# Audio transformer layer: pooled windows, orthogonalised attention, routed expert feed-forward

A Trainium2 kernel in raw Bass, and a series of changes to it. Each change is traced through the code, then its result is given.

The kernel pools audio into 94 windows, projects them, attends over orthogonalised head matrices and applies a feed-forward network whose hidden-layer weights are chosen per pair of batch entries. Most phases walk 16 chunks of four pairs, with two slots in many buffers picked by the chunk's parity; helpers such as `staggered` peel the first chunks in Python and run most of the others in a `Fori`. Each phase opens a block with one instruction stream per engine that it uses, and counting semaphores order TensorE, ScalarE, VectorE, Pool and the DMAs. In `orthogonalise` the VectorE stream is a mostly serial chain: `step` increments `dve_step` and waits for its own count, while `count` only increments. That chain eliminates an augmented matrix `aug` without pivoting, scales the result into `rows`, and reduces `rows` column by column to find signs.

## The inputs

The reference program's inputs, by name, type and shape:

~~~text
x: float32 [128, 64, 750]
L0_tok_w: float32 [1, 64]
L0_tok_b: float32 [1]
L0_attn_w_qkv: float32 [192, 64]
L0_attn_b_qkv: float32 [192]
L0_attn_w_proj: float32 [64, 64]
L0_attn_b_proj: float32 [64]
L0_attn_scale: float32 []
L0_attn_riem_scale: float32 []
L0_attn_grassman_scale: float32 []
L0_attn_bn_gamma: float32 [24]
L0_attn_bn_beta: float32 [24]
L0_attn_bn_mean: float32 [24]
L0_attn_bn_var: float32 [24]
L0_attn_conv_w: float32 [8, 24]
L0_attn_conv_b: float32 [8]
L0_ffn_route_id: int32 [64]
L0_ffn_Wi: float32 [128, 64]
L0_ffn_bi: float32 [128]
L0_ffn_Wr: float32 [2, 16, 128, 128]
L0_ffn_br: float32 [2, 16, 128]
L0_ffn_Ws: float32 [2, 1, 128, 128]
L0_ffn_bs: float32 [2, 1, 128]
L0_ffn_Wo: float32 [64, 128]
L0_ffn_bo: float32 [64]
~~~

## The kernel

This version passes the check below. Parts that the changes do not touch are left out, as marked.

~~~python
from contextlib import ExitStack
import numpy as np
import concourse.bass as bass
import concourse.mybir as mybir
F32 = mybir.dt.float32
BF16 = mybir.dt.bfloat16
I32 = mybir.dt.int32
ALU = mybir.AluOpType
ACT = mybir.ActivationFunctionType
AX = mybir.AxisListType
B, C, T = 128, 64, 750
WIN = 8
N = (T + WIN - 1) // WIN
NP = 96
TP = N * WIN
H, D = 8, 8
PAIRS = B // 2
NT, NTAU = 6, 12
HID, EXP, LAYERS = 128, 16, 2
GP = 16
NG = PAIRS // GP
CP = 4
NCH = PAIRS // CP
HALF = TP // 2
LN_EPS = 1e-5
BN_EPS = 1e-5
def raw(ap, offset, pattern):
    return bass.AP(ap.tensor, offset, pattern)
# ... lines 29 to 35 left out
def constants(nc, p, x_g, x_in, ps_score, k):
    sem = nc.semaphore
    with ExitStack() as ctx:
# ... lines 39 to 43 left out
        upper = ctx.enter_context(nc.sbuf_tensor("upper", [128, 1], F32))
        mask4 = ctx.enter_context(nc.sbuf_tensor("mask4", [128, 4], F32))
        bn_rows = ctx.enter_context(nc.sbuf_tensor("bn_rows", [128, 4, 24], F32))
        dot_sum = ctx.enter_context(nc.sbuf_tensor("dot_sum", [128, 1], F32))
        w_in = ctx.enter_context(nc.sbuf_tensor("w_in", [128, 4, 64], F32))
        wi_in = ctx.enter_context(nc.sbuf_tensor("wi_in", [128, 64], F32))
        wo_in = ctx.enter_context(nc.sbuf_tensor("wo_in", [64, 128], F32))
        bias_in = ctx.enter_context(nc.sbuf_tensor("bias_in", [35, 128], F32))
# ... lines 52 to 54 left out
        route_f = ctx.enter_context(nc.sbuf_tensor("route_f", [1, 5, PAIRS], F32))
        ps_t = ctx.enter_context(nc.psum_tensor("ps_t", [128, 2, 512], F32))
        block = ctx.enter_context(nc.Block())
        LOADS = []
        marks = {}
        @block.sync
        def _(sp):
            def load(dst, src):
                sp.dma_start(dst, src).then_inc(param_in, 16)
                LOADS.append(1)
            load(cols[:], p["columns"])
            load(w_in[:], p["square"])
            load(k["bias_row"][:].rearrange("n b f -> n (b f)"), raw(p["rows"], 0, [[0, NP], [1, 2 * 3 * C]]))
            load(k["bo_row"][:].rearrange("n b f -> n (b f)"), raw(p["rows"], 2 * 3 * C, [[0, N], [1, 2 * C]]))
            load(bn_rows[:].rearrange("p n f -> p (n f)"), raw(p["rows"], 2 * 4 * C, [[0, 128], [1, 4 * 3 * H]]))
            load(wi_in[:, :], p["Wi"])
            load(wo_in[:, :], p["Wo"])
            load(bias_in[:, :], p["biases"])
            load(k["route_in"][:, :], p["route_id"])
            sp.wait_ge(param_in, 16 * len(LOADS))
# ... lines 75 to 78 left out
            def step(ins):
                nonlocal done
                done += 1
                ins.then_inc(pool_step, 1)
                pool.wait_ge(pool_step, done)
# ... lines 84 to 120 left out
            def step(ins):
                nonlocal done
                done += 1
                ins.then_inc(dve_step, 1)
                dve.wait_ge(dve_step, done)
# ... lines 126 to 194 left out
        def _(act):
            act.wait_ge(param_in, 16 * n_loads)
            for g in range(2):
                load_group(act, p["x"], x_g, x_in, g, g)
            act.wait_ge(dve_step, marks["bn"])
            act.activation(bn_rows[:, 3, :], bn_rows[:, 3, :], ACT.Sqrt).then_inc(act_step, 1)
            act.activation(bn_col[:, :, 1], bn_col[:, :, 1], ACT.Sqrt).then_inc(act_step, 1)
        @block.tensor
        def _(pe):
            pe.wait_ge(param_in, 16 * n_loads)
            pe.wait_ge(pool_step, marks["score_w"])
            for s in range(4):
                mm = pe.transpose(ps_t[0:64, 0, s * 128:s * 128 + 128], w_in[:, s, :], k["ident"][:])
            mm = pe.transpose(ps_t[0:64, 1, 0:128], wi_in[:, :], k["ident"][:])
            for s in range(4):
                mm = pe.matmul(ps_t[64:128, 0, s * 128:s * 128 + 128], w_in[:, s, :], k["ident"][:], start=True, stop=True)
            mm.then_inc(pe_step, 1)
            pe.matmul(ps_t[64:128, 1, 0:128], wi_in[:, :], k["ident"][:], start=True, stop=True)
            pe.transpose(ps_t[:, 1, 128:192], wo_in[:, :], k["ident"][0:64, 0:64])
            pe.transpose(ps_t[:, 1, 192:227], bias_in[0:35, :], k["ident"][0:35, 0:35]).then_inc(pe_step, 1)
            pe.wait_ge(dve_step, marks["x"])
            for n in range(GP):
                score_pair(pe, x_g, x_in, ps_score, k, 0, n, 0)
GROUP_LOADS = GP // 4
# ... lines 219 to 226 left out
def pool_windows(nc, x, x_g, x_in, ps_score, tokens, k):
    sem = nc.semaphore
    HP = GP // 2
    with ExitStack() as ctx:
# ... lines 231 to 233 left out
        soft = ctx.enter_context(nc.sbuf_tensor("soft", [64, N // 2, WIN], F32))
        rest = ctx.enter_context(nc.sbuf_tensor("rest", [64, HALF], F32))
        mid = ctx.enter_context(nc.sbuf_tensor("mid", [64, HALF], BF16))
        stat = ctx.enter_context(nc.sbuf_tensor("stat", [64, 3, N // 2], F32))
        parts = ctx.enter_context(nc.sbuf_tensor("parts", [128, 2, 2, HALF], BF16))
        w_odd = ctx.enter_context(nc.sbuf_tensor("w_odd", [128, 2, TP], F32))
        prod = ctx.enter_context(nc.sbuf_tensor("prod", [128, 2, 2, TP], F32))
        ps_spread = ctx.enter_context(nc.psum_tensor("ps_spread", [128, 4, 512], F32))
        block = ctx.enter_context(nc.Block())
        flat = soft[:].rearrange("p w k -> p (w k)")
        AHEAD = [range(2 * n, 2 * n + 2) if n < HP else range(0) for n in range(GP)]
        def halves(view):
            return view.rearrange("p (a t) -> p a t", a=2)
        @block.sync
        def _(sp):
            with sp.Fori(1, NG // 2) as n:
                for a in range(2):
                    load_group(sp, x, x_g, x_in, 2 * n + a, a, (s["even_done"], s["odd_done"]))
# ... lines 252 to 258 left out
        def _(pe):
# ... lines 260 to 263 left out
            def group(g, a, twin, has_next):
# ... lines 265 to 268 left out
                for n in range(GP):
                    pe.wait_ge(s["odd_out" if n % 2 else "even_done"], g * HP + n // 2)
                    for half in range(2):
                        for part in range(2):
# ... lines 273 to 280 left out
        def parted(eng, i, a, part):
# ... lines 282 to 284 left out
            if part == "rest":
                eng.wait_ge(s["hi_done"], i + 1)
                eng.tensor_tensor(rest[:], flat, parts[0:64, a, 0, :], ALU.subtract).then_inc(s["rest_done"], 1)
            if part == "mid":
                eng.wait_ge(s["rest_done"], i + 1)
# ... lines 290 to 292 left out
            if part == "lo":
                eng.wait_ge(s["mid_done"], i + 1)
                eng.tensor_tensor(parts[0:64, a, 1, :], rest[:], mid[:], ALU.subtract).then_inc(s["lo_done"], 1)
        @block.scalar
        def _(act):
# ... lines 298 to 309 left out
            def group(g, a, twin, has_next):
                for n in range(HP):
                    act.wait_ge(s["spread_done"], g * GP + 2 * n + 2)
                    if not (isinstance(g, int) and g == 0 and n < 2):
                        act.wait_ge(s["odd_done"], g * HP + n - 1)
                    act.activation(halves(w_odd[:, n % 2, :]), ps_spread[:, 2:4, 0:HALF], ACT.Copy).then_inc(s["odd_out"], 1)
                    if has_next:
                        for part in {3: (0, 1), 4: (2,), 5: (3,)}.get(n, ()):
# ... lines 318 to 326 left out
        def _(pool):
            def group(g, a, twin, has_next):
                for n in range(HP):
                    pool.wait_ge(s["odd_out"], g * HP + n + 1)
                    if not (isinstance(g, int) and g == 0 and n < 2):
                        pool.wait_ge(s["odd_pooled"], g * HP + n - 1)
# ... lines 333 to 346 left out
        def _(dve):
            def softmax(i, part):
                def over(view):
                    return view.unsqueeze(2).broadcast_to([64, N // 2, WIN])
                if part == 0:
                    dve.wait_ge(s["scores_out"], i + 1)
                    dve.tensor_reduce(stat[:, 0, :], soft[:], AX.X, ALU.max).then_inc(s["maxima"], 1)
                    dve.wait_ge(s["maxima"], i + 1)
                    dve.tensor_tensor(soft[:], soft[:], over(stat[:, 0, :]), ALU.subtract).then_inc(s["shifted"], 1)
                if part == 1:
                    dve.wait_ge(s["exps"], i + 1)
                    dve.tensor_reduce(stat[:, 1, :], soft[:], AX.X, ALU.add).then_inc(s["sums_done"], 1)
                    dve.wait_ge(s["sums_done"], i + 1)
                    dve.reciprocal(stat[:, 2, :], stat[:, 1, :]).then_inc(s["inv_done"], 1)
# ... lines 361 to 383 left out
def span(c, n):
    return slice(c * n, c * n + n) if isinstance(c, int) else bass.ds(c * n, n)
def two_stages(eng, count, first, second, order):
# ... lines 387 to 401 left out
    alone(second, 1, count - 1, 1, count // 2 - 1)
def staggered(eng, count, stages):
    last = max(lag for lag, _ in stages)
    def edge(c):
        for lag, part in stages:
            if 0 <= c - lag < count:
                part(c - lag, (c - lag) % 2)
    peeled = max(2, last + last % 2)
    for c in range(peeled):
        edge(c)
    with eng.Fori(peeled // 2, count // 2) as twice:
        for parity in range(2):
            for lag, part in stages:
                part(2 * twice + parity - lag, (parity - lag) % 2)
    for c in range(count, count + last):
        edge(c)
def later(c, behind):
    return not isinstance(c, int) or c >= behind
def centre(nc, x_cm, xc, rstd_t, width, k, o_cm=None):
    sem = nc.semaphore
    tag = "c1_" if o_cm is not None else "c0_"
    with ExitStack() as ctx:
        names = "added proj_done mean_done centered squared var_done std_done rstd_done turned"
        s = {n: ctx.enter_context(sem(tag + n)) for n in names.split()}
        sq = ctx.enter_context(nc.sbuf_tensor(tag + "sq", [128, 2, CP, width], F32))
        std = ctx.enter_context(nc.sbuf_tensor(tag + "std", [width, B], F32))
        rstd = ctx.enter_context(nc.sbuf_tensor(tag + "rstd", [width, B], F32))
        ps_proj = ctx.enter_context(nc.psum_tensor(tag + "proj", [128, 2, 512], F32))
        ps_mean = ctx.enter_context(nc.psum_tensor(tag + "mean", [128, 2, 512], F32))
        ps_var = ctx.enter_context(nc.psum_tensor(tag + "var", [width, 512], F32))
        ps_turn = ctx.enter_context(nc.psum_tensor(tag + "turn", [128, 512], F32))
        block = ctx.enter_context(nc.Block())
        W = CP * width
        def part_of(t, c):
            return t[:, span(c, CP), 0:width]
        def rows(bank):
            return bank.rearrange("p (r m) -> p r m", r=CP)
        @block.tensor
        def _(pe):
# ... lines 441 to 444 left out
            def mean(c, a):
                pe.wait_ge(s["added"], 1 if o_cm is None else c + 1)
                if later(c, 2):
                    pe.wait_ge(s["centered"], c - 1)
# ... lines 449 to 460 left out
        def _(act):
            def square(c, a):
                act.wait_ge(s["centered"], c + 1)
                if later(c, 2):
                    act.wait_ge(s["var_done"], c - 1)
                act.activation(sq[:, a], part_of(xc, c), ACT.Square).then_inc(s["squared"], 1)
            staggered(act, NCH, [(0, square)])
            act.wait_ge(s["var_done"], NCH)
            act.activation(std[:], ps_var[:, 0:B], ACT.Sqrt, bias=k["ln_eps"][0:width, 0:1]).then_inc(s["std_done"], 1)
        @block.vector
        def _(dve):
            def add(c, a):
                dve.wait_ge(s["proj_done"], c + 1)
                dve.scalar_tensor_tensor(out=part_of(x_cm, c), in0=rows(ps_proj[:, a, 0:W]), scalar=k["proj_bias"],
                                         in1=part_of(x_cm, c), op0=ALU.add, op1=ALU.add).then_inc(s["added"], 1)
            def subtract(c, a):
                dve.wait_ge(s["mean_done"], c + 1)
                if o_cm is not None:
                    dve.wait_ge(s["added"], c + 1)
                dve.tensor_tensor(part_of(xc, c), part_of(x_cm, c), rows(ps_mean[:, a, 0:W]), ALU.subtract).then_inc(s["centered"], 1)
            if o_cm is None:
                dve.tensor_copy(x_cm[:, :, N:NP], x_cm[:, :, N - 2:N]).then_inc(s["added"], 1)
# ... lines 483 to 488 left out
def mask_rstd(pool, rstd_t, rstd_of, rstd_done, masked, width, k):
    def mask(c, a):
        if later(c, 2):
            pool.wait_ge(rstd_done, c - 1)
        pool.tensor_tensor(rstd_of[:, a], rstd_t[:, 0:width].unsqueeze(1).broadcast_to([128, CP, width]),
                           k["pair_mask"][:, span(c, CP)].unsqueeze(2).broadcast_to([128, CP, width]), ALU.mult).then_inc(masked, 1)
    staggered(pool, NCH, [(0, mask)])
def project(nc, xc, rstd_t, gram, v_dram, top_dram, k):
    sem = nc.semaphore
    with ExitStack() as ctx:
# ... lines 499 to 507 left out
        rstd_of = ctx.enter_context(nc.sbuf_tensor("rstd_of", [128, 2, CP, NP], F32))
        xn = ctx.enter_context(nc.sbuf_tensor("xn", [128, 2, CP, NP], F32))
        tok = ctx.enter_context(nc.sbuf_tensor("tok", [96, 2, CP, 2, 192], F32))
        ps_rstd = ctx.enter_context(nc.psum_tensor("ps_rstd", [128, 512], F32))
        ps_tok = ctx.enter_context(nc.psum_tensor("ps_tok", [96, CP, 512], F32))
        ps_gram = ctx.enter_context(nc.psum_tensor("ps_gram", [128, 512], F32))
        block = ctx.enter_context(nc.Block())
        W = CP * NP
        def flat(view):
            return view.rearrange("p r m -> p (r m)")
        @block.sync
        def _(sp):
            def store(c, a):
                sp.wait_ge(tok_out, CP * (c + 1))
                sp.dma_start(v_dram[bass.ds(c * 2 * CP, 2 * CP)].rearrange("b m f -> m b f"),
                             tok[:, a].rearrange("p r b f -> p (r b) f")[:, :, 128:192]).then_inc(stored[a], 16)
                sp.dma_start(top_dram[bass.ds(c * 2 * CP, 2 * CP)].rearrange("b m f -> m b f"),
                             tok[0:8, a].rearrange("p r b f -> p (r b) f")[:, :, 0:128]).then_inc(stored[a], 16)
            with sp.Fori(0, (NCH) // 2) as twice:
                c = twice * 2
                store(c, 0)
                store(c + 1, 1)
            for a in range(2):
                sp.wait_ge(stored[a], 32 * NCH // 2)
        @block.tensor
        def _(pe):
# ... lines 534 to 556 left out
        def _(pool):
            mask_rstd(pool, rstd_t, rstd_of, rstd_done, masked, NP, k)
        @block.scalar
        def _(act):
            def keep(c, a):
                act.wait_ge(xn_done, c + 1)
                act.activation(xc[:, span(c, CP), :], xn[:, a], ACT.Copy).then_inc(xn_kept, 1)
            def grams_out(c, a):
                act.wait_ge(gram_done, c + 1)
                act.activation(gram[:, span(c, 2 * CP), :], ps_gram[:, 0:256].rearrange("p (b e) -> p b e", e=32), ACT.Copy).then_inc(gram_out, 1)
            staggered(act, NCH, [(0, keep), (2, grams_out)])
        @block.vector
        def _(dve):
            def normed(c, a):
                dve.wait_ge(rstd_done, c + 1)
                if later(c, 2):
                    dve.wait_ge(tok_done, CP * (c - 1))
                    dve.wait_ge(xn_kept, c - 1)
                dve.tensor_tensor(xn[:, a], xc[:, span(c, CP), :], ps_rstd[:, 0:W].rearrange("p (r m) -> p r m", r=CP),
                                  ALU.mult).then_inc(xn_done, 1)
            def rows_out(c, a):
                if later(c, 2):
                    dve.wait_ge(stored[a], 16 * (c - a))
                    dve.wait_ge(gram_done, c - 1)
                for r in range(CP):
                    dve.wait_ge(tok_done, CP * c + r + 1)
                    dve.tensor_tensor(tok[:, a, r].rearrange("p b f -> p (b f)"), ps_tok[:, r, 0:384],
                                      k["bias_row"][:].rearrange("p b f -> p (b f)"), ALU.add).then_inc(tok_out, 1)
            staggered(dve, NCH, [(0, normed), (1, rows_out)])
def orthogonalise(nc, p, gram, m_t, top_dram, xn, q_cm, k_cm, k):
    sem = nc.semaphore
    KH = 2 * H
    with ExitStack() as ctx:
# ... lines 590 to 601 left out
        wr_in = ctx.enter_context(nc.sbuf_tensor("wr_in", [128, LAYERS, EXP + 1, HID], F32))
        aug = ctx.enter_context(nc.sbuf_tensor("aug", [128, KH, D, 3 * D], F32))
        top = ctx.enter_context(nc.sbuf_tensor("top", [128, D, KH, D], F32))
        rows = ctx.enter_context(nc.sbuf_tensor("head_rows", [128, KH, D, D], F32))
        prods = ctx.enter_context(nc.sbuf_tensor("prods", [128, KH, D, D], F32))
        prods_t = ctx.enter_context(nc.sbuf_tensor("prods_t", [128, KH, D - 1, D], F32))
        piv = ctx.enter_context(nc.sbuf_tensor("piv", [128, KH], F32))
        inv_piv = ctx.enter_context(nc.sbuf_tensor("inv_piv", [128, KH], F32))
        fac = ctx.enter_context(nc.sbuf_tensor("fac", [128, KH, D], F32))
        diag = ctx.enter_context(nc.sbuf_tensor("diag", [128, KH, D], F32))
        rs = ctx.enter_context(nc.sbuf_tensor("rs", [128, KH, D], F32))
        newton = ctx.enter_context(nc.sbuf_tensor("newton", [128, KH, D], F32))
        sign = ctx.enter_context(nc.sbuf_tensor("sign", [128, KH, D], F32))
        wq = ctx.enter_context(nc.sbuf_tensor("wq", [128, H, D, D], F32))
        m_sum = ctx.enter_context(nc.sbuf_tensor("m_sum", [128, D, 2, H, D], F32))
        ps_turn = ctx.enter_context(nc.psum_tensor("ps_turn", [128, 8, 512], F32))
        block = ctx.enter_context(nc.Block())
        marks = {}
        @block.sync
        def _(sp):
            sp.dma_start(top[:].rearrange("p n k d -> p (n k d)"), top_dram.rearrange("b m f -> b (m f)")).then_inc(top_in, 16)
            for l in range(LAYERS):
                sp.dma_start(wr_in[:, l, EXP, :], p["Ws"][l, 0]).then_inc(experts_in[l], 16)
                sp.dma_start(wr_in[:, l, 0:EXP, :], p["Wr"][l].rearrange("e o i -> o e i")).then_inc(experts_in[l], 16)
        @block.gpsimd
        def _(pool):
            pool.wait_ge(aug_zero, 1)
            for i in range(D):
                pool.memset(aug[:, :, i, D + i], 1.0).then_inc(aug_zero, 1)
        @block.scalar
        def _(act):
            def queries_keys(c, a):
                for s, out in enumerate((q_cm, k_cm)):
                    act.wait_ge(qk_done, 2 * c + s + 1)
                    act.activation(out[:, span(c, CP), :], ps_turn[:, 4 + 2 * a + s, 0:CP * NP].rearrange("p (r m) -> p r m", r=CP),
                                   ACT.Identity, bias=k["qkv_bias"][:, s:s + 1]).then_inc(qk_out, 1)
            act.wait_ge(top_in, 16)
            act.activation(aug[:, :, :, 2 * D:3 * D], top[:].rearrange("p n k d -> p k d n"), ACT.Copy).then_inc(top_turned, 1)
            staggered(act, NCH, [(0, queries_keys)])
            act.wait_ge(dve_step, DIAG_STEP)
            act.activation(rs[:], diag[:], ACT.Sqrt).then_inc(roots, 1)
            for n, (l, lo, hi) in enumerate(EXPERT_BANKS):
                act.wait_ge(experts_done, n + 1)
                act.activation(k["ffn_w"][:, lo:hi, l, 0:HID], ps_turn[:, 4 + n % 4, 0:HID * (hi - lo)].rearrange("p (e f) -> p e f", f=HID),
                               ACT.Copy).then_inc(experts_out, 1)
        @block.vector
        def _(dve):
            done = 0
            def count(ins):
                nonlocal done
                done += 1
                ins.then_inc(dve_step, 1)
            def step(ins):
                count(ins)
                dve.wait_ge(dve_step, done)
            def tt(out, a, b, op):
                step(dve.tensor_tensor(out, a, b, op))
            dve.memset(aug[:, :, :, D:2 * D], 0.0).then_inc(aug_zero, 1)
            dve.wait_ge(aug_zero, 1 + D)
            for n in range(2):
                dve.wait_ge(turned, n + 1)
                step(dve.tensor_copy(aug[:].rearrange("p k i c -> p (k i) c")[:, :, 4 * n:4 * n + 4].rearrange("p a e -> p e a"),
                                     ps_turn[:, n, :].rearrange("p (e a) -> p e a", e=4)))
            dve.wait_ge(top_turned, 1)
            for j in range(D - 1):
                left = D - 1 - j
                step(dve.reciprocal(inv_piv[:], aug[:, :, j, j]))
                tt(fac[:, :, 0:left], aug[:, :, j + 1:D, j], inv_piv[:].unsqueeze(2).broadcast_to([128, KH, left]), ALU.mult)
                places = ((slice(j + 1, j + 1 + D), prods), (slice(2 * D, 3 * D), prods_t))
                for place, product in places:
                    count(dve.tensor_tensor(product[:, :, 0:left, :], fac[:, :, 0:left].unsqueeze(3).broadcast_to([128, KH, left, D]),
                                            aug[:, :, j, place].unsqueeze(2).broadcast_to([128, KH, left, D]), ALU.mult))
                dve.wait_ge(dve_step, done)
                for place, product in places:
                    count(dve.tensor_tensor(aug[:, :, j + 1:D, place], aug[:, :, j + 1:D, place], product[:, :, 0:left, :], ALU.subtract))
                dve.wait_ge(dve_step, done)
            step(dve.tensor_copy(diag[:], aug[:].rearrange("p k i c -> p k (i c)")[:, :, 0:D * 3 * D:3 * D + 1]))
            assert done == DIAG_STEP
            dve.wait_ge(roots, 1)
            step(dve.reciprocal(rs[:], rs[:]))
            tt(newton[:], rs[:], rs[:], ALU.mult)
            tt(newton[:], newton[:], diag[:], ALU.mult)
            step(dve.tensor_scalar(newton[:], newton[:], -0.5, 1.5, ALU.mult, ALU.add))
            tt(rs[:], rs[:], newton[:], ALU.mult)
            tt(rows[:], aug[:, :, :, 2 * D:3 * D].rearrange("p k d n -> p k n d"), rs[:].unsqueeze(2).broadcast_to([128, KH, D, D]), ALU.mult)
            for j in range(D):
                left = D - 1 - j
                step(dve.tensor_scalar(sign[:, :, j], rows[:, :, j, j], 0.0, -2.0, ALU.is_ge, ALU.mult))
                if not left:
                    break
                step(dve.scalar_tensor_tensor(out=piv[:], in0=rows[:, :, j, j], scalar=-1.0, in1=sign[:, :, j], op0=ALU.add, op1=ALU.subtract))
                step(dve.reciprocal(inv_piv[:], piv[:]))
                tt(fac[:, :, 0:left], rows[:, :, j + 1:D, j], inv_piv[:].unsqueeze(2).broadcast_to([128, KH, left]), ALU.mult)
                tt(prods[:, :, 0:left, 0:left], fac[:, :, 0:left].unsqueeze(3).broadcast_to([128, KH, left, left]),
                   rows[:, :, j, j + 1:D].unsqueeze(2).broadcast_to([128, KH, left, left]), ALU.mult)
                tt(rows[:, :, j + 1:D, j + 1:D], rows[:, :, j + 1:D, j + 1:D], prods[:, :, 0:left, 0:left], ALU.subtract)
            step(dve.tensor_scalar(sign[:], sign[:], 1.0, None, ALU.add))
            tt(sign[:], sign[:], rs[:], ALU.mult)
            tt(sign[:, 0:H, :], sign[:, 0:H, :], sign[:, H:KH, :], ALU.mult)
            tt(wq[:], aug[:, 0:H, :, D:2 * D], sign[:, 0:H, :].unsqueeze(3).broadcast_to([128, H, D, D]), ALU.mult)
            m_view = m_sum[:, :, 0].rearrange("p d h e -> p h d e")
            for j in range(D - 1, -1, -1):
                n = j + 1
                out = m_view if j == D - 1 else prods[:, 0:H, 0:n, 0:n]
                tt(out, wq[:, :, j, 0:n].unsqueeze(3).broadcast_to([128, H, n, n]),
                   aug[:, H:KH, j, D:D + n].unsqueeze(2).broadcast_to([128, H, n, n]), ALU.mult)
                if j < D - 1:
                    tt(m_view[:, :, 0:n, 0:n], m_view[:, :, 0:n, 0:n], prods[:, 0:H, 0:n, 0:n], ALU.add)
            step(dve.tensor_copy(m_sum[:, :, 1].rearrange("p d h e -> p d (h e)"), m_sum[:, :, 0].rearrange("p d h e -> p d (h e)")))
            marks["m"] = done
            for n in range(2):
                dve.wait_ge(m_turned, n + 1)
                for b in range(2):
                    q = slice(64 * b, 64 * b + 64)
                    step(dve.tensor_copy(m_t[q, :, 4 * n:4 * n + 4].rearrange("p i d -> p d i"),
                                         ps_turn[q, 2 + n, :].rearrange("p (d i b) -> p d i b", d=4, b=2)[:, :, :, b]))
        @block.tensor
        def _(pe):
# ... lines 720 to 730 left out
            staggered(pe, NCH, [(0, queries_keys)])
            pe.wait_ge(qk_out, 2 * NCH)
            for n, (l, lo, hi) in enumerate(EXPERT_BANKS):
                pe.wait_ge(experts_in[l], 32)
# ... lines 735 to 748 left out
                mm.then_inc(experts_done, 1)
            pe.wait_ge(dve_step, marks["m"])
            for d in range(D):
                mm = pe.transpose(ps_turn[:, 2 + d // 4, 128 * (d % 4):128 * (d % 4) + 128],
# ... lines 753 to 755 left out
EXPERT_BANKS = [(l, EXP, EXP + 1) for l in range(LAYERS)] + [(l, e, e + 4) for l in range(LAYERS) for e in range(0, EXP, 4)]
DIAG_STEP = 2 + 6 * (D - 1) + 1
def attend(nc, q_cm, k_cm, m_t, o_cm, v_dram, k):
    sem = nc.semaphore
    N2 = 2 * N
    with ExitStack() as ctx:
# ... lines 762 to 765 left out
        def sb(name, shape):
            return ctx.enter_context(nc.sbuf_tensor(name, shape, F32))
# ... lines 768 to 782 left out
        ps_dot = ctx.enter_context(nc.psum_tensor("ps_dot", [128, 2, 512], F32))
        ps_a = ctx.enter_context(nc.psum_tensor("ps_a", [128, 3, 512], F32))
        ps_x = ctx.enter_context(nc.psum_tensor("ps_x", [128, 512], F32))
        ps_b = ctx.enter_context(nc.psum_tensor("ps_b", [128, 512], F32))
        ps_o = ctx.enter_context(nc.psum_tensor("ps_o", [128, 512], F32))
# ... lines 788 to 795 left out
        @block.sync
        def _(sp):
            def load(i, a):
                if not isinstance(i, int):
                    sp.wait_ge(s["v_ready"], i - 1)
                for b in range(2):
                    src = v_dram[span(2 * i + b, 1)].rearrange("b (mj mi t) f -> mi mj (b t f)", mi=2, t=NT)
                    for mi in range(2):
                        sp.dma_start(v_rep[64 * mi:64 * mi + 64, a, b, :], src[mi].unsqueeze(0).broadcast_to([8, 8, NT * C])).then_inc(v_in[a], 16)
            load(0, 0)
            load(1, 1)
            with sp.Fori(1, (PAIRS) // 2) as twice:
                i = twice * 2
                load(i, 0)
                load(i + 1, 1)
        @block.gpsimd
        def _(pool):
            def build(i, a, n):
                pool.tensor_tensor(m_blk[:, a], m_t[:, span(i, 1), :].broadcast_to([128, 16, D]),
                                   k["mask16"][:].unsqueeze(2).broadcast_to([128, 16, D]), ALU.mult).then_inc(s["m_ready"], 1)
                if not (isinstance(i, int) and i < 2):
                    pool.wait_ge(s["keys_used"], i - 1)
# ... lines 818 to 823 left out
                for mi in range(2):
                    pool.tensor_tensor(k_mix[:, a, :, mi], key[:, NT * mi:NT * mi + NT].unsqueeze(2).broadcast_to([128, NT, H, 8]),
                                       k["conv1"].unsqueeze(1).unsqueeze(3).broadcast_to([128, NT, H, 8]), ALU.mult).then_inc(s["keys_ready"], 1)
                pool.wait_ge(s["kt_out"], i + 1)
                blocked(1, k_turn[:, a].rearrange("p (mj tau) -> p tau mj", tau=NTAU)).then_inc(s["turned_ready"], 1)
# ... lines 829 to 876 left out
            def step(i, a, has_prev, has_next):
                prev = i - 1
                pe.wait_ge(s["q_ready"], i + 1)
                pe.wait_ge(s["keys_ready"], 3 * (i + 1))
                pe.wait_ge(s["turned_ready"], i + 1)
                for g in range(6):
                    j, mi = divmod(g, 2)
                    if has_prev or g >= 2:
                        pe.wait_ge(s["squared"], 6 * i + g - 1)
                    for t in (2 * j, 2 * j + 1):
                        mm = pe.matmul(ps_dot[:, g % 2, N2 * (t % 2):N2 * (t % 2) + N2],
                                       k_blk[:, a, mi * NT + t].rearrange("p k h m -> p (k h m)"), q_z[:, a, :], start=True, stop=True)
                    mm.then_inc(s["dots_done"], 1)
                    if has_prev and g == 0:
                        soft(prev, 1 - a, 0)
                    if has_prev and g == 2:
                        soft(prev, 1 - a, 1)
                    if has_next and g == 3:
                        turn_keys(i + 1, 1 - a)
                if has_prev:
                    pe.wait_ge(s["sub_done"], prev + 1)
                for j in range(3):
                    for t in (2 * j, 2 * j + 1):
                        mm = pe.matmul(ps_a[:, j, N2 * (t % 2):N2 * (t % 2) + N2], k_mix[:, a, t].rearrange("p q o m -> p (q o m)"),
                                       q_z[:, a, :], start=(t % 2 == 0), stop=False, skip_group_check=True)
                    if j == 2:
                        mm.then_inc(s["keys_used"], 1)
                    for mi in range(2):
                        pe.wait_ge(s["squared"], 6 * i + 2 * j + mi + 1)
                        mm = pe.matmul(ps_a[64 * mi:64 * mi + 64, j, 0:2 * N2], k["mix_w"][:], sq[:, 2 * j + mi, :],
                                       start=False, stop=True, skip_group_check=True)
                mm.then_inc(s["mixed"], 1)
                if has_prev:
                    soft(prev, 1 - a, 2)
# ... lines 911 to 929 left out
            def step(i, a, has_prev, has_next):
                for g in range(6):
                    if has_prev and g == 0:
                        act.wait_ge(s["mixed"], i)
                    act.wait_ge(s["dots_done"], 6 * i + g + 1)
                    act.activation(sq[:, g, :], ps_dot[:, g % 2, 0:2 * N2], ACT.Square).then_inc(s["squared"], 1)
                    if has_prev and g == 2:
                        shift_out(i - 1)
                    if has_next and g == 3:
                        turned_out(i + 1, 1 - a)
                if has_prev:
                    exps(i - 1)
# ... lines 942 to 946 left out
        def _(dve):
# ... lines 948 to 954 left out
            def maxima(prev):
                dve.wait_ge(s["mixed"], prev + 1)
                dve.wait_ge(s["max_turned"], prev)
                dve.tensor_reduce(top[:], ps_a[:, :, 0:2 * N2].rearrange("p j (t n) -> p n j t", t=2), AX.XY, ALU.max).then_inc(s["max_done"], 1)
                dve.wait_ge(s["max_turned"], prev + 1)
                dve.tensor_reduce(top16[:].rearrange("p b m o -> p (b m o)"), ps_x[0:N, 0:256].rearrange("p (q m) -> p q m", m=8),
# ... lines 961 to 963 left out
                dve.tensor_tensor(top_e[:], top16[:, :, 0].unsqueeze(3).broadcast_to([N, 2, H, 8]),
                                  top16[:, :, 1].unsqueeze(3).broadcast_to([N, 2, H, 8]), ALU.max).then_inc(s["max_ready"], 1)
            def output(i):
                dve.wait_ge(s["av_done"], i + 1)
# ... lines 968 to 970 left out
            def shifted(prev, first=False):
                dve.wait_ge(s["max_out"], prev + 1)
                dve.wait_ge(s["av_done"], prev)
                dve.tensor_tensor(prob[:].rearrange("p (j t) n -> p j t n", t=2), ps_a[:, :, 0:2 * N2].rearrange("p j (t n) -> p j t n", t=2),
                                  shift[:].unsqueeze(1).unsqueeze(1).broadcast_to([128, 3, 2, N2]), ALU.subtract).then_inc(s["sub_done"], 1)
            def sums_of(prev):
                dve.wait_ge(s["exp_done"], prev + 1)
                dve.tensor_reduce(sums[:, 0, :], prob[:, 0:4, :].rearrange("p t n -> p n t"), AX.X, ALU.add)
                dve.tensor_tensor(sums[:, 1, :], prob[:, 4, :], prob[:, 5, :], ALU.add).then_inc(s["sum_done"], 1)
            def step(i, a, has_prev, has_next):
                if has_prev:
                    maxima(i - 1)
                if has_next:
                    queries(i + 1, 1 - a)
                if has_prev:
                    shifted(i - 1)
                    if has_prev == "two":
                        output(i - 2)
                    sums_of(i - 1)
# ... lines 990 to 1005 left out
LAYER_BANKS = (4, 5, 1, 2)
def feed_forward(nc, h1, xc, rstd_t, out, k):
    sem = nc.semaphore
    with ExitStack() as ctx:
# ... lines 1010 to 1013 left out
        def sb(name, shape):
            return ctx.enter_context(nc.sbuf_tensor(name, shape, F32))
        rstd_of = sb("f_rstd_of", [128, 2, CP, N])
        h1_of = sb("h1_of", [128, 2, CP, N])
        xn = sb("f_xn", [128, 2, CP, N])
        hid = sb("hid", [128, 3, CP, 2, N])
        w_sel = sb("w_sel", [128, 2, CP, LAYERS, HID + 1])
        rows = sb("rows", [N, 2, CP, 2 * C])
        ps = ctx.enter_context(nc.psum_tensor("ps_f", [128, 8, 512], F32))
        block = ctx.enter_context(nc.Block())
        W = CP * N
        def flat(view):
            return view.rearrange("p r m -> p (r m)")
        @block.sync
        def _(sp):
            def store(c, a):
                sp.wait_ge(s["row_out"], c + 1)
                sp.dma_start(out[span(c, 2 * CP)].rearrange("b n f -> n b f"),
                             rows[:, a].rearrange("n r (b f) -> n (r b) f", b=2)).then_inc(stored[a], 16)
            with sp.Fori(0, (NCH) // 2) as twice:
                c = twice * 2
                store(c, 0)
                store(c + 1, 1)
            for a in range(2):
                sp.wait_ge(stored[a], 16 * NCH // 2)
        @block.gpsimd
        def _(pool):
            def select(c, a):
                if not (isinstance(c, int) and c < 2):
                    for out in (s["even_out"], s["odd_out"]):
                        pool.wait_ge(out, CP * (c - 1))
                    pool.wait_ge(s["rstd_done"], c - 1)
                pool.tensor_tensor(rstd_of[:, a], rstd_t[:, 0:N].unsqueeze(1).broadcast_to([128, CP, N]),
                                   k["pair_mask"][:, span(c, CP)].unsqueeze(2).broadcast_to([128, CP, N]), ALU.mult).then_inc(s["masked"], 1)
                for r in range(CP):
                    e = pool.value_load(k["route"][0:1, span(c * CP + r, 1)], min_val=0, max_val=EXP)
                    pool.tensor_copy(w_sel[:, a, r].rearrange("p l f -> p (l f)"),
                                     k["ffn_w"][:, bass.ds(e, 1)].rearrange("p e l f -> p (e l f)")).then_inc(s["sel_done"], 1)
            select(0, 0)
            select(1, 1)
            with pool.Fori(1, (NCH) // 2) as twice:
                c = twice * 2
                select(c, 0)
                select(c + 1, 1)
        @block.tensor
        def _(pe):
            def norm(part, c, a, n):
                pe.wait_ge(s["masked"], c + 1)
                pe.wait_ge(s["xn_done"], c)
                pe.matmul(ps[:, 0, 0:W], k["batch_sel"][:], flat(rstd_of[:, a]), start=True, stop=True).then_inc(s["rstd_done"], 1)
            def hidden(c, r, l):
                pe.wait_ge(s["odd_out" if r % 2 else "even_out"], CP * c + CP // 2 * l + r // 2 + 1)
            def layer(l, c, a, rs):
                for r in rs:
                    u = l * CP + r
                    if l == 0:
                        pe.wait_ge(s["sel_done"], CP * c + r + 1)
                    else:
                        hidden(c, r, 0)
                    pe.wait_ge(s["odd_out" if r % 2 else "even_out"], CP * c + max(u // 2 - 1, 0))
                    pe.matmul(ps[:, LAYER_BANKS[u % 4], 0:2 * N], w_sel[:, a, r, l, 0:HID], hid[:, l, r].rearrange("p b n -> p (b n)"),
                              start=True, stop=True).then_inc(s["lay_done"], 1)
# ... lines 1076 to 1098 left out
        def _(act):
            def layers(part, c, a, n):
                if part == 0:
                    act.wait_ge(s["lay_done"], 2 * CP * c)
                    act.wait_ge(s["hid_done"], 2 * c + 1)
                    act.activation(hid[:, 0, :, 0, :], ps[:, 3, 0:W].rearrange("p (r n) -> p r n", r=CP), ACT.Relu,
                                   bias=k["ffn_bias"][:, 34:35]).then_inc(s["hid_out"], 1)
                    return
                act.wait_ge(s["out_done"], c)
                for u in range(0, 2 * CP, 2):
                    l, r = divmod(u, CP)
                    act.wait_ge(s["lay_done"], 2 * CP * c + u + 1)
                    act.activation(hid[:, l + 1, r].rearrange("p b n -> p (b n)"), ps[:, LAYER_BANKS[u % 4], 0:2 * N], ACT.Relu,
                                   bias=w_sel[:, a, r, l, HID:HID + 1]).then_inc(s["even_out"], 1)
            two_stages(act, NCH, None, layers, [(1, 0), (1, 1)])
        @block.vector
        def _(dve):
# ... lines 1116 to 1122 left out
            def layers(part, c, a, n):
                if part == 0:
                    dve.wait_ge(s["lay_done"], 2 * CP * c)
                    dve.wait_ge(s["hid_done"], 2 * c + 2)
                    dve.tensor_scalar(hid[:, 0, :, 1, :], ps[:, 7, 0:W].rearrange("p (r n) -> p r n", r=CP), k["ffn_bias"][:, 34:35], 0.0,
                                      ALU.add, ALU.max).then_inc(s["hid_out"], 1)
                    return
                dve.wait_ge(s["out_done"], c)
                for u in range(1, 2 * CP, 2):
                    l, r = divmod(u, CP)
                    dve.wait_ge(s["lay_done"], 2 * CP * c + u + 1)
                    dve.tensor_scalar(hid[:, l + 1, r].rearrange("p b n -> p (b n)"), ps[:, LAYER_BANKS[u % 4], 0:2 * N],
                                      w_sel[:, a, r, l, HID:HID + 1], 0.0, ALU.add, ALU.max).then_inc(s["odd_out"], 1)
                dve.wait_ge(stored[a], 16 * n)
                dve.wait_ge(s["out_done"], c + 1)
                dve.tensor_tensor(rows[:, a], ps[0:N, 6, :].rearrange("p (r f) -> p r f", r=CP),
                                  k["bo_row"][:].rearrange("p b f -> p (b f)").unsqueeze(1).broadcast_to([N, CP, 2 * C]),
                                  ALU.add).then_inc(s["row_out"], 1)
            two_stages(dve, NCH, norm, layers, [(1, 0), (0, 0), (1, 1)])
def audio_layer(nc, p, out, debug=None):
    with ExitStack() as ctx:
        def sb(name, shape, dt=F32):
            return ctx.enter_context(nc.sbuf_tensor(name, shape, dt))
# ... lines 1146 to 1160 left out
        v_dram = nc.dram_tensor("v_rows", (B, NP, C), F32).ap()
        top_dram = nc.dram_tensor("top_rows", (B, D, 2 * C), F32).ap()
        with ExitStack() as first:
            x_g = first.enter_context(nc.sbuf_tensor("x_g", [128, 2, GP, TP], F32))
            k["score_w"] = first.enter_context(nc.sbuf_tensor("score_w", [128, GP, 32], F32))
            k["pair_sel"] = first.enter_context(nc.sbuf_tensor("pair_sel", [128, 2, GP, 128], BF16))
            ps_score = first.enter_context(nc.psum_tensor("ps_score", [64, 512], F32))
            x_in = [[first.enter_context(nc.semaphore(f"x_in{a}{q}")) for q in range(GROUP_LOADS)] for a in range(2)]
            constants(nc, p, x_g, x_in, ps_score, k)
            pool_windows(nc, p["x"], x_g, x_in, ps_score, tokens, k)
        with nc.sbuf_tensor("q_cm", [128, PAIRS, NP], F32) as q_cm, nc.sbuf_tensor("k_cm", [128, PAIRS, NP], F32) as k_cm, \
                nc.sbuf_tensor("m_t", [128, PAIRS, D], F32) as m_t, nc.sbuf_tensor("rstd_t", [128, NP], F32) as rstd_t:
            with nc.sbuf_tensor("gram", [128, B, 32], F32) as gram:
                with nc.sbuf_tensor("xc", [128, PAIRS, NP], F32) as xc:
# ... lines 1175 to 1180 left out
def laid_out(given):
    g = {name.replace("L0_", "").replace("attn_", "").replace("ffn_", ""): np.asarray(a) for name, a in given.items()}
    def col(a):
        return np.asarray(a).reshape(-1, 1)
    def by_head(a):
        return np.tile(np.repeat(a, 8, axis=0), (2, 1))
    wide = np.repeat(np.asarray(g["conv_w"]).T[H:3 * H], 8, axis=0)
    columns = [
        np.tile(g["b_qkv"].reshape(3, C).T, (2, 1)),
        np.tile(col(g["b_proj"]), (2, 1)),
        np.repeat(col(g["tok_b"]), 128, axis=0),
        np.tile(col(g["tok_w"]), (2, 1)),
# ... lines 1193 to 1203 left out
    rows = [np.tile(g["b_qkv"], 2), np.tile(g["bo"], 2), g["bn_gamma"], g["bn_beta"], g["bn_mean"], g["bn_var"]]
    return {
        "x": g["x"], "columns": np.concatenate(columns, axis=1), "square": np.tile(square, (2, 1, 1)),
# ... lines 1207 to 1210 left out
def kernel(**inputs):
# ... lines 1212 to 1217 left out
    for name, a in laid_out(inputs).items():
        a = _np.ascontiguousarray(a)
        arrays[f"in_{name}_dram"] = a
        p[name] = nc.dram_tensor(f"in_{name}_dram", a.shape, _mybir.dt.from_np(a.dtype), kind="ExternalInput").ap()
    out = nc.dram_tensor("out_0_dram", (B, N, C), F32, kind="ExternalOutput").ap()
# ... lines 1223 to 1226 left out
~~~

## The check

Each version is built for the chip and then run in the instruction-level simulator with its race detector on. The run must end, and the outputs must be finite and agree with the reference within bounds. A version can fail by a data race (a PSUM bank conflict among them), a semaphore race, a deadlock, NaN or inf, wrong values, a read of memory that it has not written, or a refusal by the build. The simulator fills memory that was never written with NaN and refuses most reads of bytes that still belong to an earlier tile.

## Change 1, to the kernel above

~~~diff
--- before.py
+++ after.py
@@ -683,7 +683,15 @@
             tt(newton[:], newton[:], diag[:], ALU.mult)
             step(dve.tensor_scalar(newton[:], newton[:], -0.5, 1.5, ALU.mult, ALU.add))
             tt(rs[:], rs[:], newton[:], ALU.mult)
-            tt(rows[:], aug[:, :, :, 2 * D:3 * D].rearrange("p k d n -> p k n d"), rs[:].unsqueeze(2).broadcast_to([128, KH, D, D]), ALU.mult)
+            dve.wait_ge(top_in, 16)
+            for d in range(D):
+                cols = D - d
+                out = rows if d == 0 else prods
+                tt(out[:, :, :, 0:cols] if d else out[:], top[:, :, :, d].rearrange("p n k -> p k n").unsqueeze(3).broadcast_to([128, KH, D, cols]),
+                   aug[:, :, d:D, D + d].unsqueeze(2).broadcast_to([128, KH, D, cols]), ALU.mult)
+                if d:
+                    tt(rows[:, :, :, d:D], rows[:, :, :, d:D], prods[:, :, :, 0:cols], ALU.add)
+            tt(rows[:], rows[:], rs[:].unsqueeze(2).broadcast_to([128, KH, D, D]), ALU.mult)
             for j in range(D):
                 left = D - 1 - j
                 step(dve.tensor_scalar(sign[:, :, j], rows[:, :, j, j], 0.0, -2.0, ALU.is_ge, ALU.mult))
~~~

The change builds `rows` in `orthogonalise` from `top` and the `D:2 * D` block of `aug`, one column `d` at a time, instead of from the `2 * D:3 * D` block. Two things are to be checked: whether `aug[:, :, d:D, D + d]` with `top[:, :, :, d]` sums to the product it replaces, and whether the waits on `top_in` and `dve_step` order every access to `top`, `prods` and `rows`.

The `D:2 * D` block of `aug` starts as zeros, with 1.0 put at `aug[:, :, i, D + i]`. Seven passes subtract multiples of row `j` from later rows, so the block ends as a unit lower-triangular matrix, zero wherever i < d. The same row operations act on columns 16 to 23, loaded as transposed `top`, so the element in row i, column 16 + n is the sum over d ≤ i of `top` at (n, d) times entry (i, d). The loop forms those terms: d = 0 writes all eight columns of `rows`, and each later `prods` holds `D - d` columns, added at `rows[:, :, :, d:D]`. The multiply by `rs` follows.

`top` is written by one DMA, which raises `top_in` to 16; the wait stands before the first VectorE read, and ScalarE only reads `top`. `prods` and `rows` belong to VectorE alone, and every `tt` awaits its own count before the next issues. The `DIAG_STEP` assertion comes earlier, at 45, and `marks["m"]` takes the running `done`, so the 15 added steps are counted.

Verdict: it passes the check.

Result: the version passed the check.

## Change 2, to the kernel above

~~~diff
--- before.py
+++ after.py
@@ -1039,12 +1039,13 @@
         @block.gpsimd
         def _(pool):
             def select(c, a):
-                if not (isinstance(c, int) and c < 2):
-                    for out in (s["even_out"], s["odd_out"]):
-                        pool.wait_ge(out, CP * (c - 1))
+                if later(c, 2):
                     pool.wait_ge(s["rstd_done"], c - 1)
                 pool.tensor_tensor(rstd_of[:, a], rstd_t[:, 0:N].unsqueeze(1).broadcast_to([128, CP, N]),
                                    k["pair_mask"][:, span(c, CP)].unsqueeze(2).broadcast_to([128, CP, N]), ALU.mult).then_inc(s["masked"], 1)
+                if later(c, 2):
+                    for values in (s["even_out"], s["odd_out"]):
+                        pool.wait_ge(values, CP * (c - 1))
                 for r in range(CP):
                     e = pool.value_load(k["route"][0:1, span(c * CP + r, 1)], min_val=0, max_val=EXP)
                     pool.tensor_copy(w_sel[:, a, r].rearrange("p l f -> p (l f)"),
~~~

The change moves the Pool engine's waits on `even_out` and `odd_out` in `select` from before the `rstd_of` write to after it. Two things are to be checked: whether the wait on `rstd_done` at `c - 1` alone covers every reader of `rstd_of[:, a]` before it is overwritten, and whether the moved waits still cover every reader of `w_sel[:, a]` before its copies.

The `norm` matmul reads `flat(rstd_of[:, a])` and adds one to `rstd_done` per chunk. Slot `a` at chunk c last held chunk c - 2. A count of c - 1 means the matmuls of chunks 0 to c - 2, since the Trainium skill's page "TensorE: Matmul & The Clock Gate" states that MATMULs end in program order. The wait therefore covers the slot's reader before the write.

`w_sel[:, a, r, l, 0:HID]` feeds the layer matmuls, and column `HID` feeds the bias operands. ScalarE takes u = 0, 2, 4, 6 and VectorE u = 1, 3, 5, 7, each after `lay_done` reaches `2 * CP * c + u + 1`, so the matmul of that u has finished. Each chunk adds four to `even_out` and four to `odd_out`, and `CP * (c - 1)` on both covers all eight bias readers of each chunk through c - 2, and with them the eight matmuls.

The waits still precede `for r in range(CP)` in Pool's stream. They concern chunk c - 2, whose copies Pool issued two calls earlier, and before the change Pool waited for the same counts sooner, so the move adds no circle of waits.

Verdict: it passes the check.

Result: the version passed the check.

## Change 3, to the kernel above

~~~diff
--- before.py
+++ after.py
@@ -671,10 +671,11 @@
                 for place, product in places:
                     count(dve.tensor_tensor(product[:, :, 0:left, :], fac[:, :, 0:left].unsqueeze(3).broadcast_to([128, KH, left, D]),
                                             aug[:, :, j, place].unsqueeze(2).broadcast_to([128, KH, left, D]), ALU.mult))
-                dve.wait_ge(dve_step, done)
                 for place, product in places:
+                    dve.wait_ge(dve_step, done - 1)
                     count(dve.tensor_tensor(aug[:, :, j + 1:D, place], aug[:, :, j + 1:D, place], product[:, :, 0:left, :], ALU.subtract))
-                dve.wait_ge(dve_step, done)
+                dve.wait_ge(dve_step, done - 1)
+            dve.wait_ge(dve_step, done)
             step(dve.tensor_copy(diag[:], aug[:].rearrange("p k i c -> p k (i c)")[:, :, 0:D * 3 * D:3 * D + 1]))
             assert done == DIAG_STEP
             dve.wait_ge(roots, 1)
~~~

The change relaxes two `dve_step` waits in the elimination loop from `done` to `done - 1`, moves one inside the `place` loop, and adds a full wait after the loop. Two things are to be checked: whether each subtraction's `done - 1` covers the multiply that wrote its `prods` or `prods_t`, and whether the next pass touches nothing that the unfinished subtraction on `aug[:, :, j + 1:D, 2 * D:3 * D]` still uses.

Two copies precede the loop, and each pass adds six counts. In pass `j` the `prods` multiply is 5 + 6j, the `prods_t` multiply 6 + 6j, and the subtractions 7 + 6j and 8 + 6j. The Trainium skill's page "PSUM — Partial Sum Buffer" calls VectorE's queue strict FIFO, so the counts arrive in this order. The first `done - 1` is 5 + 6j, which covers `prods`; the second, after one more count, is 6 + 6j, which covers `prods_t`. The first subtraction may overlap the `prods_t` multiply, but it writes rows above `j` in columns up to 14, while that multiply reads row `j` in columns 16 to 23.

The third wait is 7 + 6j, so the subtraction on columns 16 to 23 may be unfinished. The next instruction is the reciprocal of `aug[:, :, j, j]`, in a column below 8 that the finished subtraction wrote; its output is `inv_piv`. Its own `step` waits for 9 + 6j, which takes in the open subtraction. After the last pass the full wait precedes `diag`.

Verdict: it passes the check.

Result: the version passed the check.

## Change 4, to the kernel above

~~~diff
--- before.py
+++ after.py
@@ -1030,10 +1030,7 @@
                 sp.wait_ge(s["row_out"], c + 1)
                 sp.dma_start(out[span(c, 2 * CP)].rearrange("b n f -> n b f"),
                              rows[:, a].rearrange("n r (b f) -> n (r b) f", b=2)).then_inc(stored[a], 16)
-            with sp.Fori(0, (NCH) // 2) as twice:
-                c = twice * 2
-                store(c, 0)
-                store(c + 1, 1)
+            staggered(sp, NCH, [(0, store)])
             for a in range(2):
                 sp.wait_ge(stored[a], 16 * NCH // 2)
         @block.gpsimd
~~~

The change replaces the explicit `Fori` over `store` in `feed_forward` with `staggered(sp, NCH, [(0, store)])`, which peels the first two chunks. Two things are to be checked: whether the peeled and looped calls store each chunk exactly once with its own `a`, so that `stored[a]` reaches the values awaited, and whether `store` selects the right rows of `out` and the right `row_out` count for both integer and loop-valued `c`.

`NCH` is 64 // 4 = 16 and the only lag is 0, so `peeled` is 2. `edge(0)` and `edge(1)` call `store(0, 0)` and `store(1, 1)`. `Fori(1, 8)` makes seven trips of two calls with c = `2 * twice + parity` and `a` = `parity`, which are chunks 2 to 15. The closing range, 16 to 16, is empty. That is 16 stores, eight per slot at 16 each, so each `stored[a]` ends at 128, and the final wait on `16 * NCH // 2` asks for 128. The slot is always the chunk's parity and a Python integer, as indexing `stored` needs.

`span` returns `slice(c * n, c * n + n)` for an integer and `bass.ds(c * n, n)` otherwise. With n = `2 * CP` = 8, chunks 0 and 1 take rows 0 to 7 and 8 to 15 of `out`, and the loop takes 16 to 127. VectorE adds one to `row_out` after filling `rows[:, a]` for each chunk, and every `store` waits for c + 1 before its DMA, so the chunk's rows are complete when they are read.

Verdict: it passes the check.

Result: the version passed the check.

## Change 5, to the kernel above

~~~diff
--- before.py
+++ after.py
@@ -687,15 +687,15 @@
             for j in range(D):
                 left = D - 1 - j
                 step(dve.tensor_scalar(sign[:, :, j], rows[:, :, j, j], 0.0, -2.0, ALU.is_ge, ALU.mult))
+                step(dve.tensor_scalar(sign[:, :, j], sign[:, :, j], 1.0, None, ALU.add))
                 if not left:
                     break
-                step(dve.scalar_tensor_tensor(out=piv[:], in0=rows[:, :, j, j], scalar=-1.0, in1=sign[:, :, j], op0=ALU.add, op1=ALU.subtract))
+                tt(piv[:], rows[:, :, j, j], sign[:, :, j], ALU.subtract)
                 step(dve.reciprocal(inv_piv[:], piv[:]))
                 tt(fac[:, :, 0:left], rows[:, :, j + 1:D, j], inv_piv[:].unsqueeze(2).broadcast_to([128, KH, left]), ALU.mult)
                 tt(prods[:, :, 0:left, 0:left], fac[:, :, 0:left].unsqueeze(3).broadcast_to([128, KH, left, left]),
                    rows[:, :, j, j + 1:D].unsqueeze(2).broadcast_to([128, KH, left, left]), ALU.mult)
                 tt(rows[:, :, j + 1:D, j + 1:D], rows[:, :, j + 1:D, j + 1:D], prods[:, :, 0:left, 0:left], ALU.subtract)
-            step(dve.tensor_scalar(sign[:], sign[:], 1.0, None, ALU.add))
             tt(sign[:], sign[:], rs[:], ALU.mult)
             tt(sign[:, 0:H, :], sign[:, 0:H, :], sign[:, H:KH, :], ALU.mult)
             tt(wq[:], aug[:, 0:H, :, D:2 * D], sign[:, 0:H, :].unsqueeze(3).broadcast_to([128, H, D, D]), ALU.mult)
~~~

The change adds 1.0 to each `sign` column inside the loop rather than to all of `sign` afterwards, and computes `piv` by one subtraction. Two things are to be checked: whether `rows[:, :, j, j]` minus the updated `sign[:, :, j]` equals the former `piv`, and whether every column of `sign`, the last included, gets the addition exactly once before the multiply by `rs`.

The comparison leaves -2 in `sign[:, :, j]` where the diagonal r of `rows` is at least 0, and 0 elsewhere. The former pivot was (r - 1) - sign: r + 1 for the first case and r - 1 for the second. After the added step the column holds -1 or +1, and r minus it gives the same r + 1 or r - 1, up to rounding. The magnitude is at least 1, so the reciprocal stays finite. The `step` that updated the column is awaited before `tt` issues, so the subtraction reads the new value.

The addition stands before `if not left:`, so j = 7 receives it before `break`, and j = 0 to 6 receive it on their own pass. The addition over all of `sign[:]` is gone, so each of the eight columns is raised once. Each `step` has been awaited when `tt(sign[:], sign[:], rs[:], ALU.mult)` issues. The loop now makes seven more steps in all than loop and closing addition did; `marks["m"]` is read from `done` afterwards, so the PE's wait follows that count.

Verdict: it passes the check.

Result: the version passed the check.
